# A change to a kernel

A Trainium2 kernel in raw Bass. Each change is traced through the code before it is run; then its result is given, and at the end why.

## The inputs

From the reference program:

~~~python
kernel_name = 'mk_vit_tower_postln_d1_tok_img768_r4_0dd60a'
~~~

The reference program's inputs, by name, type and shape:

~~~text
x: float32 [64, 224, 224, 3]
L0_tok_W: float32 [768, 192]
L0_tok_b: float32 [192]
L0_tok_class_token: float32 [192]
L0_tok_pos_emb: float32 [197, 192]
L0_attn_w_attn: float32 [192, 576]
L0_attn_b_attn: float32 [576]
L0_attn_w_proj: float32 [192, 192]
L0_attn_b_proj: float32 [192]
L0_ffn_Wg: float32 [192, 8]
L0_ffn_W1: float32 [8, 192, 1024]
L0_ffn_W2: float32 [8, 512, 192]
~~~

## The kernel

This version passes the check below. Parts that the changes do not touch are left out, as marked.

~~~python
from contextlib import ExitStack
import concourse.bass as bass
from concourse import mybir
F32 = mybir.dt.float32
F32R = mybir.dt.float32r
F16 = mybir.dt.float16
BF16 = mybir.dt.bfloat16
I32 = mybir.dt.int32
U32 = mybir.dt.uint32
ALU = mybir.AluOpType
ACT = mybir.ActivationFunctionType
AX = mybir.AxisListType
P = 128
B, T, C = 64, 197, 192
N = B * T
NH, HD = 12, 16
KT = 768 // P
C2 = C - P
CH = C // 2
NPAIR = B // 2
TI = T + 1
TP = 2 * TI
T1 = TI - P
STEPS = NH
NSTEP = NPAIR * STEPS
E, K2 = 8, 2
CX = E + C
WA = 4 * C + E
HID = 512
CAP = int(1.2 * N / E)
TILE3 = 3 * P
SEG = -(-CAP // TILE3) * TILE3
NSLOT = E * K2 * SEG
ROW = C + 2
FAR = 1.0e6
EPS = 1e-5
SCALE = HD ** -0.5
VW = HD + 1
HM = HID // P
WCOLS = 2 * 2 * HID + HM * C
NWORDS = 256
TRIES = 3
TILES = [(im, hf, im * TI + hf * P, T1 if hf else P) for im in range(2) for hf in range(2)]
REAL = [T - P if hf else P for _, hf, _, _ in TILES]
VW1 = CH + NH // 2
KV = 2 * NH * VW1
ROWS_QK = 3 * 2 * HD
LAG, LAG_PV = 9, 11
PIECES = [
    (0, 3, "MX1", 1), (1, 1, "QK0", 0), (2, 4, "PR1", 1), (3, 1, "QK1", 0), (4, 1, "QK2", 1),
    (6, 2, "MX0", 0), (7, 2, "V0", 0),
    (8, 3, "PR0", 1), (8, 2, "V1", 0), (9, 4, "RT", 0), (10, 2, "V2", 1), (11, 2, "V3", 0),
]
EMBED = {3: (0, 0), 4: (0, 2), 7: (0, 4), 9: (1, 0), 10: (1, 2), 11: (1, 4)}
ALL = ("E", 1, 2, 3, 4, 5)
FIRST = 6
def stages_of(i):
    return tuple(k for k in ALL if 0 <= (i + 1 if k == "E" else i - (k - 1)) < NPAIR)
def uses(bank, stages, before=None):
    names = [n for _, _, n, _ in PIECES]
    upto = names.index(before) if before else len(names)
    return sum(1 for _, st, _, b in PIECES[:upto] if b == bank and st in stages)
def uses_before(i, bank):
    if isinstance(i, int):
        return sum(uses(bank, stages_of(n)) for n in range(i))
    return i * uses(bank, ALL) + (uses_before(FIRST, bank) - FIRST * uses(bank, ALL))
def loop(eng, first, end):
    return eng.bass.Fori(first, end, engines=[eng.engine], hint_back_edge=True)
def run_bodies(eng, body):
    for i in range(FIRST):
        body(i, i // 2, i % 2, stages_of(i))
    with loop(eng, FIRST // 2, NPAIR // 2 - 1) as it:
        for par in range(2):
            body(it * 2 + par, it, par, ALL)
    for i in range(NPAIR - 2, NPAIR + 4):
        body(i, i // 2, i % 2, stages_of(i))
def wait(eng, sem, value):
    if not (isinstance(value, int) and value <= 0):
        eng.wait_ge(sem, value)
class Words:
    def __init__(self, eng, words):
        self.eng, self.words, self.n = eng, words, 0
    def wait(self, *waits):
        for sem, value in waits:
            wait(self.eng, sem, value)
        self.n += 1
        w = self.words
        self.eng.tensor_tensor(w[:, self.n:self.n + 1], w[:, 0:1], w[:, 0:1], ALU.add)
def is_step(n):
    return not isinstance(n, int) or 0 <= n < NSTEP
class Banks:
    def __init__(self, i, stages, full, drained):
        self.i, self.stages, self.full, self.drained = i, stages, full, drained
        self.bank = {name: b for _, _, name, b in PIECES}
    def pieces(self, step):
        return [name for s, st, name, _ in PIECES if s == step and st in self.stages]
    def count(self, name):
        b = self.bank[name]
        return uses_before(self.i, b) + uses(b, self.stages, name)
    def wait_free(self, eng, name):
        wait(eng, self.drained[self.bank[name]], self.count(name))
    def wait_full(self, eng, name):
        wait(eng, self.full[self.bank[name]], self.count(name) + 1)
    def is_drained(self, name):
        return self.drained[self.bank[name]], self.count(name) + 1
    def wait_drained(self, eng, name):
        wait(eng, *self.is_drained(name))
class Chain:
    def __init__(self, eng, sem, base):
        self.eng, self.sem, self.base, self.n = eng, sem, base, 0
    def mark(self, ins):
        self.n += 1
        return ins.then_inc(self.sem, 1)
    def sync(self):
        wait(self.eng, *self.last())
    def last(self):
        return self.sem, self.base + self.n
def repeat(ap, n):
    s = list(ap.shape)
    return ap.unsqueeze(1).broadcast_to([s[0], n] + s[1:])
def attention_block(nc, d):
    with ExitStack() as ctx:
        def sb(name, shape, dt):
            return ctx.enter_context(nc.sbuf_tensor(name, shape, dt))
        def sem(name):
            return ctx.enter_context(nc.semaphore(name))
        wtok_hi, wtok_lo = (sb(n, [P, KT, 2 * P], F32R) for n in ("wtok_hi", "wtok_lo"))
        wa_hi, wa_lo = sb("wa_hi", [P, 2, WA], F32R), sb("wa_lo", [P, 2, WA], F32R)
        wp, wpt = sb("wp", [CH, 2, CX], F32), sb("wp_turned", [CH, 2, C], F32)
        wg, wgc = sb("wg", [CH, 2, E], F32), sb("wg_centred", [CH, 2, E], F32)
        share, bpc = sb("share", [CH, P], F32), sb("bp_columns", [CH, 2], F32)
        bps = sb("bp_wide", [CH, 2, P], F32)
        bqk, bv = sb("bqk", [P, 3], F32), sb("bv", [CH, 2], F32)
        bvs = sb("bv_columns", [CH, 2, P], F32)
        bp, bres = sb("bp", [P, CX], F32), sb("bres", [P, CX], F32)
        postab, biastab = sb("postab", [P, 2, TI], F32), sb("biastab", [P, 2, TI], F32)
        addend = sb("addend", [P, 2, TI], F32)
        ident = sb("ident", [P, P], F32)
        masks = sb("masks", [P, 4, P], BF16)
        identb, maskb, onesb, lowb = (masks[:, n, :] for n in range(4))
        iota8, kbase = sb("iota8", [P, E], F32), sb("kbase", [P, 4, K2], F32)
        valid, tid = sb("valid", [P, 4], F32), sb("tid", [P, 4], F32)
        half = sb("half", [P, 4], F32)
        blank = sb("blank", [P, K2, TRIES, ROW], F32)
        zeros = sb("zeros", [P, C], F32)
        word_v, word_p = sb("word_v", [1, NWORDS], F32), sb("word_p", [1, NWORDS], F32)
        x = sb("x", [P, KT, TP], F32)
        x_hi, x_lo = (sb(n, [P, KT, TP], F32R) for n in ("x_hi", "x_lo"))
        ht = [sb(f"ht{n}", [P, TP], F32) for n in range(2)]
        h0_hi, h0_lo, h1 = ([sb(f"{n}_{m}", [P, TP], F32R) for m in range(2)]
                            for n in ("h0_hi", "h0_lo", "h1"))
        qk_hi = [sb(f"qk_hi{n}", [P, TP], F32R) for n in range(3)]
        qk_lo = [sb(f"qk_lo{n}", [P, TP], F32R) for n in range(3)]
        q = [sb(f"q{n}", [P, 2, 2, NH // 2, TI], F32R) for n in range(2)]
        k = [sb(f"k{n}", [P, 2, NH // 2, TI], F32R) for n in range(2)]
        vp = [sb(f"vp{n}", [P, KV], F32) for n in range(2)]
        wtok = vp[0][:, 0:KT * 2 * P].rearrange("p (a b) -> p a b", a=KT)
        raw = vp[1][:, 0:2 * WA]
        hres = [sb(f"hres{n}", [P, 4, CX], F32) for n in range(2)]
        rm = [sb(f"rm{n}", [P, 2, P], F32) for n in range(2)]
        nm = [sb(f"nm{n}", [P, TI], F32R) for n in range(2)]
        p32 = [sb(f"p32_{n}", [P, 2, TI + T1], F32) for n in range(3)]
        ysb = sb("ysb", [P, 2, TI], F32)
        rd, rb = sb("rd", [P, 2, TI], F32), sb("rb", [CH, 2, TI], F32)
        y = [sb(f"y{n}", [CH, 2, TI], F32) for n in range(2)]
        r = sb("r", [P, 4, CX], F32)
        stats, mv = sb("stats", [P, 4, 6], F32), sb("mv", [P, 4, 2], F32)
# ... lines 168 to 178 left out
        G = [ctx.enter_context(nc.psum_tensor(f"G{n}", [P, 512], F32)) for n in range(2)]
        Y = ctx.enter_context(nc.psum_tensor("Y", [P, 512], F32))
        EB = ctx.enter_context(nc.psum_tensor("EB", [P, 512], F32))
        S = [ctx.enter_context(nc.psum_tensor(f"S{n}", [P, 512], F32)) for n in range(2)]
        ST = [ctx.enter_context(nc.psum_tensor(f"ST{n}", [P, 512], F32)) for n in range(2)]
# ... lines 184 to 187 left out
        full = [sem("general0_full"), sem("general1_full")]
        drained = [sem("general0_drained"), sem("general1_drained")]
        s_x, s_xhi, s_xlo = sem("x_loaded"), sem("x_hi_part"), sem("x_split")
        s_ef, s_ed = sem("embedded"), sem("embedding_drained")
        s_hhi, s_hlo, s_qkhi = sem("h_hi_part"), sem("h_split"), sem("qk_hi_part")
        s_qkw = [sem("qk_stored0"), sem("qk_stored1")]
        s_qkr = [[sem(f"qk_spread{im}_{n}") for n in range(2)] for im in range(2)]
        s_s, s_m = sem("scores_full"), sem("max_ready")
        s_nmd = [sem("max_row0"), sem("max_row1")]
        s_st, s_exp, s_mask = sem("turned_scores_full"), sem("exp_ready"), sem("p_masked")
        s_vc, s_pv = sem("v_copied"), sem("pv_done")
        s_yc, s_rd, s_ym = sem("y_copied"), sem("reciprocal_ready"), sem("y_ready")
        s_rb = [sem("reciprocal_spread0"), sem("reciprocal_spread1")]
        s_d3 = sem("vector_step3")
        s_var, s_rstd = sem("variance_ready"), sem("rstd_ready")
        s_dif, s_ex = sem("gate_difference"), sem("gate_exp")
        s_x1, s_slot = sem("x1_ready"), sem("slots_ready")
        s_st1 = [sem("x1_stored0"), sem("x1_stored1")]
        s_sc = [sem("rows_scattered0"), sem("rows_scattered1")]
        s_avg, s_wg, s_wpg = sem("gate_average"), sem("gate_centred"), sem("gate_folded")
        loads = [(wpt, "wpt"), (wg, "wg"), (bpc, "bpc"), (bqk, "bqk"), (bv, "bv"), (bp, "bp"), (postab, "pos"),
                 (biastab, "bias"), (ident, "ident"), (masks, "masks"), (iota8, "iota8"),
                 (kbase, "kbase"), (valid, "valid"), (tid, "tid")]
        SETS = 13
        LISTS, RESULTS = E * K2, 8
        QW, QR = 6, 9
        def body_at(i):
            return Banks(i, stages_of(i) if isinstance(i, int) else ALL, full, drained)
        def score_step(s):
            idx = (s - LAG) % STEPS
            return idx // 6, idx % 6, 2 if s < LAG else 1
        def value_step(s):
            idx = (s - LAG_PV) % STEPS
            return idx // 6, idx % 6, 2 if s < LAG_PV else 1
        def parity(par, back):
            return par if back % 2 == 0 else 1 - par
        block = ctx.enter_context(nc.Block())
        @block.sync
        def _(sp):
            sp.dma_start(wtok, d["wtok"]).then_inc(s_w, 16)
            sp.dma_start(raw, d["raw"]).then_inc(s_w, 16)
            sp.dma_start(x[:], d["xt"][0]).then_inc(s_x, 16)
            sp.dma_start(wp[:, :, E:], d["wp"]).then_inc(s_w, 16)
# ... lines 231 to 234 left out
            def spread_reciprocal(u, grp):
                sp.wait_ge(s_rd, u + 1)
                src = rd[CH:VW1, grp, :].unsqueeze(1).broadcast_to([NH // 2, HD, TI])
                sp.dma_start(rb[:, grp, :], src).then_inc(s_rb[grp], 16)
            def store_qk(g, par, t):
                g.wait_drained(sp, f"QK{t}")
                for n, src in enumerate((qk_hi, qk_lo)):
                    dst = d["qk"][par, n, :, t * P:(t + 1) * P, :].rearrange("m p c -> p m c")
                    sp.dma_start(dst, src[t][:].bitcast(F32).rearrange("p (m c) -> p m c", m=2))\
                        .then_inc(s_qkw[par], 16)
            def spread_q(par, im):
                for b in range(2):
                    for c, hl in enumerate((0, 0, 1)):
                        row = 2 * HD * c + HD * b
                        src = d["qk"][par, hl, im, b * C // 2:(b + 1) * C // 2, :]
                        sp.dma_start(q[par][row:row + HD, im, b].bitcast(F32),
                                     src.rearrange("(p j) c -> p j c", p=HD)).then_inc(s_qkr[im][par], 16)
            def spread_k(par, im):
                for c, hl in enumerate((0, 1, 0)):
                    row = 2 * HD * c
                    src = d["qk"][par, hl, im, C:2 * C, :]
                    sp.dma_start(k[par][row:row + 2 * HD, im].bitcast(F32),
                                 src.rearrange("(p j) c -> p j c", p=2 * HD)).then_inc(s_qkr[im][par], 16)
            def body(i, turn, par, stages):
                g = body_at(i)
                for s in range(STEPS):
# ... lines 261 to 264 left out
                    if 1 in stages and s in (2, 4, 5):
                        if s == 2:
                            wait(sp, s_s, (i - 1) * STEPS)
                            sp.wait_ge(s_qset, 3)
                        store_qk(g, par, (2, 4, 5).index(s))
# ... lines 270 to 290 left out
        def _(pool):
# ... lines 292 to 300 left out
            def x_rest(p, t):
                pool.wait_ge(s_xhi, p * KT + (t + 1))
                pool.tensor_tensor(x_lo[:, t], x[:, t], x_hi[:, t].bitcast(F32), ALU.subtract)\
                    .then_inc(s_xlo, 1)
            for t in range(KT):
                x_rest(0, t)
            def body(i, turn, par, stages):
                for s in range(STEPS):
# ... lines 309 to 312 left out
                    if is_step(m):
                        b = s % 3
                        words.wait((s_exp, m + 1))
                        pool.affine_select(out=p32[b][:, :, 0:P], in_=p32[b][:, :, 0:P],
                                           compare_op=ALU.is_ge, fill=0.0, base=0,
# ... lines 318 to 324 left out
                    if s < 8 and 5 in stages:
                        p, o = i - 4, par
                        t, c = s // 2, s % 2
                        if s == 0:
                            words.wait((s_clear, 16 * LISTS), (s_slot, p + 1))
                        first = 2 if c == 0 else 0
                        pool.indirect_dma_start(
                            d["lists"][:, :],
                            bass.IndirectOffsetOnAxis(ap=slot[o][0:REAL[t], t, c:c + 1], axis=0),
                            pay[o][0:REAL[t], t, first:first + ROW], None,
                            bounds_check=NSLOT - 1, oob_is_err=False).then_inc(s_sc[o], 16)
                    if s < KT and "E" in stages:
                        x_rest(i + 1, s)
# ... lines 338 to 341 left out
        def _(act):
            act.wait_ge(s_blank, 2)
            act.wait_ge(s_w, 16 * (len(loads) + 3))
            act.activation(wtok_hi[:], wtok, ACT.Copy).then_inc(s_whi, 1)
            act.wait_ge(s_wg, 2)
            act.activation(wa_hi[:].rearrange("p a b -> p (a b)"), raw, ACT.Copy).then_inc(s_whi, 1)
            def x_round(p, t):
                act.activation(x_hi[:, t], x[:, t], ACT.Copy).then_inc(s_xhi, 1)
            act.wait_ge(s_x, 16)
            for t in range(KT):
                x_round(0, t)
            def clear(i, s):
                if isinstance(i, int) and i < 4 and s % 3 == 1:
                    n = 4 * i + s // 3
                    dst = d["lists"][n * SEG:(n + 1) * SEG, :].rearrange("(p a t) c -> p a (t c)", p=P,
                                                                         t=TRIES)
                    src = blank[:, n % K2].rearrange("p t c -> p (t c)")
                    act.dma_start(dst, repeat(src, SEG // P // TRIES)).then_inc(s_clear, 16)
                if isinstance(i, int) and i in (4, 5) and s % 3 == 1:
                    n, rows = 4 * (i - 4) + s // 3, K2 * N // P
                    a, b = n * rows // RESULTS, (n + 1) * rows // RESULTS
                    act.dma_start(d["y"].rearrange("(p t) c -> p t c", p=P)[:, a:b, :],
                                  repeat(zeros[:], b - a)).then_inc(s_yclear, 16)
            def body(i, turn, par, stages):
                g = body_at(i)
                for s in range(STEPS):
                    m = (i - 1) * STEPS + (s - LAG)
                    if s % 3 == 2 and is_step((i - 1) * STEPS + (s - 1) - LAG_PV):
# ... lines 370 to 373 left out
                        act.wait_ge(s_pv, (i - 1) * STEPS + (s - LAG_PV))
                        act.activation(ysb[0:VW1, grp, :], Y[0:VW1, 0:TI], ACT.Copy).then_inc(s_yc, 1)
                    if is_step(m):
                        b = s % 3
                        act.wait_ge(s_st, m + 1)
                        wait(act, s_pv, m - 2)
                        act.activation(p32[b][:, :, 0:TI], ST[0][:, 0:TP].rearrange("p (h c) -> p h c", h=2),
                                       ACT.Exp, scale=SCALE)
                        act.activation(p32[b][0:T1, :, TI:TI + T1],
                                       ST[1][0:T1, 0:2 * T1].rearrange("p (h c) -> p h c", h=2),
                                       ACT.Exp, scale=SCALE).then_inc(s_exp, 1)
                    if s == 0 and 1 in stages:
                        if not isinstance(i, int) or i >= 2:
                            body_at(i - 1).wait_drained(act, "V3")
                        for t in range(2):
                            act.wait_ge(s_ed, i * 2 + (t + 1))
                            act.activation((h0_hi, h1)[t][par][:], ht[t][:], ACT.Copy).then_inc(s_hhi, 1)
                    for name in g.pieces(s):
                        src = G[g.bank[name]]
                        if name[:2] == "QK":
                            t = int(name[2:])
                            if t == 0:
                                wait(act, s_qkw[1 - par], (turn + par) * (QW * 16))
                            g.wait_full(act, name)
                            act.activation(qk_hi[t][:], src[:, 0:TP], ACT.Identity,
                                           bias=bqk[:, t:t + 1]).then_inc(s_qkhi, 1)
                        elif name[:2] == "MX":
                            im = int(name[2])
                            g.wait_full(act, name)
                            wait(act, s_nmd[im], (i - 2 if im else i - 1) * 16)
                            act.activation(nm[im][0:NH, :], src[0:NH, 0:TI], ACT.Copy)\
                                .then_inc(drained[g.bank[name]], 1)
                            g.wait_drained(act, name)
                            dst = q[par if im else 1 - par][ROWS_QK:ROWS_QK + 1, im]
                            act.dma_start(dst.rearrange("o b j c -> o (b j) c").bitcast(F32),
                                          nm[im][0:NH, :].bitcast(F32)).then_inc(s_nmd[im], 16)
                        elif name[0] == "V":
                            t = int(name[1])
                            im, hf, _, rows = TILES[t]
                            g.wait_full(act, name)
                            if t < 2:
                                wait(act, s_pv, (i - 2) * STEPS + 6)
                            else:
                                wait(act, s_pv, (i - 2) * STEPS + 12)
                            dst = bass.AP(vp[im], hf * NH * VW1,
                                          [[KV, rows], [6 * VW1, 2], [VW1 + HD, 6], [1, HD]])
                            act.activation(dst, src[0:rows, 0:C].rearrange("p (g h e) -> p g h e", g=2, h=6),
                                           ACT.Copy).then_inc(s_vc, 1)
                        elif name == "RT":
                            act.wait_ge(s_dif, i - 2)
                            act.activation(ex[:], dif[:], ACT.Exp).then_inc(s_ex, 1)
                    if s < KT and "E" in stages:
# ... lines 426 to 437 left out
        def _(pe):
            pe.wait_ge(s_w, 16 * (len(loads) + 3))
            pe.wait_ge(s_set, SETS)
            for f in range(2):
                mm = pe.matmul(G[0][:, 0:E], share[:], wg[:, f, :], start=(f == 0), stop=(f == 1))
            mm.then_inc(s_avg, 1)
            pe.wait_ge(s_wg, 2)
            for h in range(2):
                for f in range(2):
                    mm = pe.matmul(G[1][0:CH, h * E:(h + 1) * E], wpt[:, f, h * CH:(h + 1) * CH], wgc[:, f, :],
                                   start=(f == 0), stop=(f == 1))
            mm.then_inc(s_wpg, 1)
            pe.wait_ge(s_const, 4)
            for f in range(2):
                pe.matmul(G[1][:, 0:CX], bvs[:, f, :], wp[:, f, :], start=(f == 0), stop=False)
            for f in range(2):
                mm = pe.matmul(G[1][:, 0:E], bps[:, f, :], wgc[:, f, :], start=False, stop=(f == 1))
            mm.then_inc(s_bias, 1)
            pe.wait_ge(s_wsplit, 1)
            def five(out, lhs, rhs):
                for n in range(5):
                    mm = pe.matmul(out, lhs[n], rhs[n], start=(n == 0), stop=(n == 4))
                return mm
            def embed(p, ft, k0):
                if ft == 0:
                    pe.wait_ge(s_xlo, p * KT + (k0 + 2))
                if k0 == 0:
                    wait(pe, s_ed, p * 2 + ft)
                w = slice(ft * P, (ft + 1) * P)
                for t in (k0, k0 + 1):
                    for c, (wt, xp) in enumerate(((wtok_hi, x_hi), (wtok_lo, x_hi), (wtok_hi, x_lo))):
                        mm = pe.matmul(EB[:, 0:TP], wt[:, t, w], xp[:, t],
                                       start=(t == 0 and c == 0), stop=(t == KT - 1 and c == 2))
                if k0 == KT - 2:
                    mm.then_inc(s_ef, 1)
            for ft in range(2):
                for k0 in range(0, KT, 2):
                    embed(0, ft, k0)
            def turned_scores(im, j, qt, kt):
                rows = slice(0, ROWS_QK + 1)
                pe.matmul(ST[0][:, 0:TP], kt[rows, im, j, 0:P], qt[rows, im, :, j, :],
                          start=True, stop=True)
                return pe.matmul(ST[1][0:T1, 0:2 * T1], kt[rows, im, j, P:TI], qt[rows, im, :, j, P:TI],
                                 start=True, stop=True)
            def scores(im, j, qt, kt):
                rows = slice(0, ROWS_QK)
                for b in range(2):
                    pe.matmul(S[1][0:T1, b * TI:(b + 1) * TI], qt[rows, im, b, j, P:TI],
                              kt[rows, im, j, :], start=(b == 0), stop=False)
                    pe.matmul(S[0][:, b * P:(b + 1) * P], qt[rows, im, b, j, 0:P],
                              kt[rows, im, j, 0:P], start=(b == 0), stop=False)
                pe.matmul(S[0][:, 0:2 * P], identb, repeat(maskb, 2), start=False, stop=True)
                own = S[1][0:T1, 0:TP].rearrange("p (h c) -> p h c", h=2)[:, :, P:TI]
                return pe.matmul(own, identb[0:T1, 0:T1], repeat(maskb[0:T1, 0:T1], 2), start=False, stop=True)
            def values(im, j, b):
                for hh in range(2):
                    h = 2 * j + hh
                    v0 = vp[im][:, h * VW1:(h + 1) * VW1]
                    v1 = vp[im][0:T1, (NH + h) * VW1:(NH + h + 1) * VW1]
                    pe.matmul(Y[0:VW1, 0:TI], v0, p32[b][:, hh, 0:TI],
                              start=(h % 6 == 0), stop=False)
                    mm = pe.matmul(Y[0:VW1, P:TI], v1, p32[b][0:T1, hh, TI:TI + T1],
                                   start=False, stop=(h % 6 == 5))
                return mm
            def body(i, turn, par, stages):
                g = body_at(i)
                for s in range(STEPS):
                    n = (i - 1) * STEPS + s
                    if is_step(n - LAG):
                        im, j, back = score_step(s)
                        pr = parity(par, back)
                        if j == 0:
                            pe.wait_ge(s_nmd[im], (i - back + 1) * 16)
                        wait(pe, s_exp, n - LAG)
                        turned_scores(im, j, q[pr], k[pr]).then_inc(s_st, 1)
                    if 2 in stages:
                        if s % 6 == 0:
                            pe.wait_ge(s_qset, 3)
                            pe.wait_ge(s_qkr[s // 6][1 - par], (turn + par) * (QR * 16))
                        wait(pe, s_m, n)
                        scores(s // 6, s % 6, q[1 - par], k[1 - par]).then_inc(s_s, 1)
                    if is_step(n - LAG_PV):
                        im, j, back = value_step(s)
# ... lines 521 to 528 left out
                    for name in g.pieces(s):
                        b = g.bank[name]
                        if name[:2] == "MX":
                            im = int(name[2])
                            pe.wait_ge(s_m, (i - 1) * STEPS + (0 if im else 6))
                            g.wait_free(pe, name)
                            pe.transpose(G[b][:, 0:P], rm[im][:, 0, :], ident[:])
# ... lines 536 to 561 left out
                        elif name[:2] == "PR":
# ... lines 563 to 565 left out
                            for hf in range(2):
                                rows, col = T1 if hf else P, hf * P
                                for f in range(2):
                                    mm = pe.matmul(G[b][0:rows, hf * CX:(hf + 1) * CX],
                                                   y[im][:, f, col:col + rows], wp[:, f, :],
                                                   start=(f == 0), stop=(f == 1))
                            mm.then_inc(full[b], 1)
                        elif name == "RT":
                            pe.wait_ge(s_dif, i - 2)
# ... lines 575 to 586 left out
        def _(dve):
# ... lines 588 to 592 left out
            dve.wait_ge(s_w, 16 * (len(loads) + 3))
            dve.tensor_tensor(addend[:], postab[:], biastab[:], ALU.add).then_inc(s_const, 1)
            dve.tensor_copy(bvs[:], bv[:].unsqueeze(2).broadcast_to([CH, 2, P])).then_inc(s_const, 1)
            dve.tensor_copy(bps[:], bpc[:].unsqueeze(2).broadcast_to([CH, 2, P])).then_inc(s_const, 1)
            dve.wait_ge(s_avg, 1)
            gates = raw.rearrange("p (a b) -> p a b", a=2)[:, :, 3 * C:3 * C + E]
            dve.tensor_tensor(gates, gates, repeat(G[0][:, 0:E], 2), ALU.subtract).then_inc(s_wg, 1)
            dve.tensor_tensor(wgc[:], wg[:], repeat(G[0][0:CH, 0:E], 2), ALU.subtract).then_inc(s_wg, 1)
            dve.wait_ge(s_wpg, 1)
            dve.tensor_copy(wp[:, :, 0:E], G[1][0:CH, 0:2 * E].rearrange("p (a b) -> p a b", a=2))\
# ... lines 603 to 608 left out
            dve.wait_ge(s_bias, 1)
            dve.tensor_tensor(bres[:], G[1][:, 0:CX], bp[:], ALU.add).then_inc(s_const, 1)
            dve.wait_ge(s_wsplit, 1)
            for n in range(2):
# ... lines 613 to 617 left out
            dve.wait_ge(s_const, 5)
            words = Words(dve, word_v)
            D3 = 24
            def embedded(p, t):
                dve.wait_ge(s_ef, p * 2 + (t + 1))
                wait(dve, s_hlo, p * 2)
                dve.scalar_tensor_tensor(
                    out=ht[t][:].rearrange("p (a b) -> p a b", a=2),
                    in0=EB[:, 0:TP].rearrange("p (a b) -> p a b", a=2),
                    scalar=1.0 / 255.0, in1=repeat(addend[:, t], 2),
                    op0=ALU.mult, op1=ALU.add).then_inc(s_ed, 1)
            embedded(0, 0)
            embedded(0, 1)
            def body(i, turn, par, stages):
                g = body_at(i)
                p = i - 3
                ch = Chain(dve, s_d3, p * D3)
                pb = pay[1 - par]
                for s in range(STEPS):
                    n = (i - 1) * STEPS + s
                    if 2 in stages:
                        im, j = s // 6, s % 6
                        if j == 0:
                            if im:
                                wait(dve, s_nmd[1], (i - 2) * 16)
                            else:
                                wait(dve, s_nmd[0], (i - 1) * 16)
                        dve.wait_ge(s_s, n + 1)
                        dve.tensor_reduce(rm[im][:, 0, j:j + 7:6],
                                          S[0][:, 0:2 * P].rearrange("p (h c) -> p h c", h=2),
                                          AX.X, ALU.max, negate=True)
                        dve.tensor_reduce(rm[im][0:T1, 1, j:j + 7:6],
                                          S[1][0:T1, 0:TP].rearrange("p (h c) -> p h c", h=2),
                                          AX.X, ALU.max, negate=True).then_inc(s_m, 1)
                    if s % 3 == 1 and is_step(n - LAG_PV - 3):
                        im, j, back = value_step((s - 3) % STEPS)
                        back = back if s >= 3 else 3 if s == 1 else back
                        grp = j // 3
                        u = (i - back) * 4 + (2 * im + grp)
                        dve.wait_ge(s_rb[grp], ((i - back) * 2 + (im + 1)) * 16)
                        if grp == 0:
                            if im:
                                prev = body_at(i - 1)
                                if "PR1" in [nm_ for _, st, nm_, _ in PIECES if st in prev.stages]:
                                    prev.wait_drained(dve, "PR1")
                            else:
                                prev = body_at(i - 1)
                                if "PR0" in [nm_ for _, st, nm_, _ in PIECES if st in prev.stages]:
                                    prev.wait_drained(dve, "PR0")
                        dve.tensor_tensor(y[im][:, grp, :], ysb[0:CH, grp, :], rb[:, grp, :],
                                          ALU.mult).then_inc(s_ym, 1)
                    if s % 3 == 2 and is_step(n - LAG_PV - 1):
                        im, j, back = value_step(s - 1)
                        grp = j // 3
                        u = (i - back) * 4 + (im * 2 + grp)
# ... lines 673 to 683 left out
                    for name in g.pieces(s):
                        b = g.bank[name]
                        src = G[b]
                        if name[:2] == "QK":
                            t = int(name[2])
                            dve.wait_ge(s_qkhi, i * 3 + (t + 1))
                            dve.scalar_tensor_tensor(
                                out=qk_lo[t][:], in0=src[:, 0:TP], scalar=bqk[:, t:t + 1],
                                in1=qk_hi[t][:].bitcast(F32), op0=ALU.add, op1=ALU.subtract)\
                                .then_inc(drained[b], 1)
                        elif name[0] == "V":
# ... lines 695 to 697 left out
                            dve.tensor_tensor(hres[1 - par][0:rows, t, :], src[0:rows, C:C + CX],
                                              bres[0:rows, :], ALU.add).then_inc(drained[b], 1)
                        elif name[:2] == "PR":
                            im = int(name[2])
# ... lines 702 to 710 left out
                            if name == "PR1":
# ... lines 712 to 715 left out
                                ch.mark(ins)
                                words.wait(ch.last())
                                for t in range(4):
                                    ins = dve.bn_aggr(mv[:, t, :], stats[:, t, :])
# ... lines 720 to 739 left out
                    if s == 6 and 4 in stages:
                        words.wait(ch.last())
                        for t in range(4):
                            ins = dve.max(top[:, t, :], r[:, t, 0:E])
                        ch.mark(ins)
                        words.wait(ch.last())
                        for t in range(4):
                            ins = dve.max_index(topi[:, t, :], top[:, t, :], r[:, t, 0:E])
# ... lines 748 to 800 left out
def expert_block(nc, d):
    CPE = K2 * SEG // TILE3
    NC2 = 2 * CPE
    W1C = 2 * 2 * HID
    with ExitStack() as ctx:
        def sb(name, shape, dt):
            return ctx.enter_context(nc.sbuf_tensor(name, shape, dt))
        def sem(name):
            return ctx.enter_context(nc.semaphore(name))
        ident = sb("e_ident", [P, P], F32)
# ... lines 811 to 815 left out
        rows = [sb(f"rows{n}", [P, 3, ROW], F32) for n in range(2)]
# ... lines 817 to 828 left out
        XT = [ctx.enter_context(nc.psum_tensor(f"XT{n}", [P, 512], F32)) for n in range(2)]
        UP = [ctx.enter_context(nc.psum_tensor(f"UP{n}", [P, 512], F32)) for n in range(2)]
        GT = [ctx.enter_context(nc.psum_tensor(f"GT{n}", [P, 512], F32)) for n in range(2)]
        Y = [ctx.enter_context(nc.psum_tensor(f"Y{n}", [P, 512], F32)) for n in range(2)]
# ... lines 833 to 842 left out
        def layout(cc):
            return (0, C, C + 1) if cc % CPE < CPE // 2 else (2, 0, 1)
        def weight_piece(j):
            if j < 8:
                w = W1C // 8
                return slice(j * w, (j + 1) * w), (j // 4, slice(j % 4 * w, (j % 4 + 1) * w))
            m = (j - 8) * (HM // 2)
            return slice(W1C + m * C, W1C + (m + HM // 2) * C), slice(m, m + HM // 2)
        def parts(j, e):
            cols, to = weight_piece(j)
            src = raw[e][:, cols]
            if j < 8:
                return src, w1_hi[e][:, to[0], to[1]], w1_lo[e][:, to[0], to[1]]
            return src.rearrange("p (m c) -> p m c", c=C), w2[e][:, to, 0, :], w2[e][:, to, 1, :]
        block = ctx.enter_context(nc.Block())
        @block.sync
        def _(sp):
            sp.dma_start(ident[:], d["ident"]).then_inc(s_id, 16)
            for e in range(2):
                sp.dma_start(raw[e][:], d["wexp"][e]).then_inc(s_raw[e], 16)
# ... lines 863 to 876 left out
        def _(pool):
# ... lines 878 to 884 left out
            def scatter(it, cc, t):
                n = 3 * cc + t
                words.wait((s_yout, it * (3 * NC2) + (n + 1)))
                q = 3 * (cc % 2) + t
                pool.indirect_dma_start(
                    d["y"][:, :], bass.IndirectOffsetOnAxis(ap=target[cc % 4][:, t:t + 1], axis=0),
                    yout[q][:], None, bounds_check=K2 * N - 1, oob_is_err=False)\
                    .then_inc(s_out[q], 16)
            def columns_twice(it, cc):
                q, (x0, _, _) = cc % 2, layout(cc)
                words.wait((s_rows[q], it * (NC2 // 2 * 16) + 16 * (cc // 2 + 1)),
                      (s_xt, it * NC2 + max(cc - 1, 0)))
                pool.tensor_copy(twice[q][:].rearrange("p t (a b) -> p t a b", a=2),
                                 rows[q][:, :, x0 + P:x0 + C].unsqueeze(2).broadcast_to([P, 3, 2, C2]))\
                    .then_inc(s_twice, 1)
            with loop(pool, 0, E // 2) as it:
                columns_twice(it, 0)
                for cc in range(NC2):
# ... lines 903 to 905 left out
                    if j == 0:
                        pool.wait_ge(s_raw[e], (it + (1 if e else 2)) * 16)
                    words.wait((s_ug, it * (4 * NC2) + 4 * cc))
                    src, hi, _ = parts(j, e)
                    pool.tensor_copy(hi, src).then_inc(s_whi, 1)
# ... lines 911 to 918 left out
        def _(pe):
            pe.wait_ge(s_id, 16)
            def turn_rows(it, cc):
                x0, _, _ = layout(cc)
                pe.wait_ge(s_rows[cc % 2], it * (NC2 // 2 * 16) + 16 * (cc // 2 + 1))
                for t in range(3):
                    pe.transpose(XT[0][:, t * P:(t + 1) * P], rows[cc % 2][:, t, x0:x0 + P], ident[:])
                pe.wait_ge(s_twice, it * NC2 + (cc + 1))
                for t in range(3):
                    mm = pe.transpose(XT[1][:, t * P:(t + 1) * P], twice[cc % 2][:, t, :], ident[:])
                mm.then_inc(s_xt, 1)
            def first(it, cc, m):
                n, q, e = 4 * cc + m, cc % 2, cc // CPE
# ... lines 932 to 939 left out
                for bank, c in ((GT[m % 2], HID + m * P), (UP[m % 2], m * P)):
                    w = slice(c, c + P)
                    for k, (a, b) in enumerate(((w1_hi[e][:, 0, w], x0_hi[q]), (w1_hi[e][:, 0, w], x0_lo[q]),
                                                (w1_lo[e][:, 0, w], x0_hi[q]), (w1_hi[e][:, 1, w], x1[q]),
                                                (w1_lo[e][:, 1, w], x1[q]))):
                        mm = pe.matmul(bank[:, 0:TILE3], a, b[:], start=(k == 0), stop=(k == 4))
                mm.then_inc(s_ug, 1)
            def second(it, cc, t):
                n, q, e = 3 * cc + t, cc % 2, cc // CPE
# ... lines 949 to 956 left out
                for m in range(HM):
                    def wide():
                        return pe.matmul(y[:, 0:2 * C], a_hi[q][:, m, c],
                                         w2[e][:, m].rearrange("p a b -> p (a b)"),
                                         start=(m == 0), stop=(m == HM - 1))
# ... lines 962 to 964 left out
                    if m == HM - 1:
                        mm = wide()
                mm.then_inc(s_y, 1)
            with loop(pe, 0, E // 2) as it:
                turn_rows(it, 0)
# ... lines 970 to 979 left out
        def _(act):
            def rows_hi(it, cc):
                act.wait_ge(s_xt, it * NC2 + (cc + 1))
                act.activation(x0_hi[cc % 2][:], XT[0][:, 0:TILE3], ACT.Copy).then_inc(s_xhi, 1)
                act.activation(x1[cc % 2][:], XT[1][:, 0:TILE3], ACT.Copy).then_inc(s_xhi, 1)
            def y_lo(it, cc, t):
                n = 3 * cc + t
                act.wait_ge(s_y, it * (3 * NC2) + (n + 1))
                act.activation(ylo[n % 2][:], Y[n % 2][:, C:2 * C], ACT.Copy,
                               scale=wt[cc % 4][:, t:t + 1]).then_inc(s_ylo, 1)
            def hidden_hi(it, cc, m):
                act.wait_ge(s_a, it * (4 * NC2) + (4 * cc + m + 1))
                act.activation(a_hi[cc % 2][:, m], a32[m % 2][:], ACT.Copy).then_inc(s_ahi, 1)
            with loop(act, 0, E // 2) as it:
                rows_hi(it, 0)
# ... lines 995 to 1008 left out
        def _(dve):
            def split_piece(k, j, e):
                dve.wait_ge(s_whi, k)
                src, hi, lo = parts(j, e)
                dve.tensor_tensor(lo, src, hi.bitcast(F32), ALU.subtract).then_inc(s_wlo, 1)
# ... lines 1014 to 1030 left out
            def y_out(it, cc, t):
                n, q = 3 * cc + t, 3 * (cc % 2) + t
                dve.wait_ge(s_ylo, it * (3 * NC2) + (n + 1))
                dve.wait_ge(s_out[q], it * (NC2 // 2 * 16) + 16 * (cc // 2)) if cc >= 2 else \
                    dve.wait_ge(s_out[q], it * (NC2 // 2 * 16))
                dve.scalar_tensor_tensor(out=yout[q][:], in0=Y[n % 2][:, 0:C], scalar=wt[cc % 4][:, t:t + 1],
                                         in1=ylo[n % 2][:], op0=ALU.mult, op1=ALU.add).then_inc(s_yout, 1)
            def hidden_lo(it, cc, m):
                dve.wait_ge(s_ahi, it * (4 * NC2) + (4 * cc + m + 1))
                dve.tensor_tensor(a_lo[cc % 2][:, m], a32[m % 2][:], a_hi[cc % 2][:, m].bitcast(F32),
                                  ALU.subtract).then_inc(s_alo, 1)
            with loop(dve, 0, E // 2) as it:
                rows_lo(it, 0)
                for cc in range(NC2):
                    for m in range(HM):
                        dve.wait_ge(s_alo, it * (4 * NC2) + max(4 * cc + m - 1, 0))
                        dve.wait_ge(s_gate, it * (4 * NC2) + (4 * cc + m + 1))
                        dve.tensor_tensor(a32[m % 2][:], UP[m % 2][:, 0:TILE3], gate[m % 2][:], ALU.mult)\
# ... lines 1049 to 1059 left out
def last_block(nc, d, out):
    TPP = 6
    NB = 4
    NCH = N // (P * TPP) // NB * NB
    REST = N - NCH * P * TPP
    RT = 5
    RP = REST // RT
    assert RP * RT == REST and RP <= P
    with ExitStack() as ctx:
        def sb(name, shape, dt):
            return ctx.enter_context(nc.sbuf_tensor(name, shape, dt))
        def sem(name):
            return ctx.enter_context(nc.semaphore(name))
# ... lines 1073 to 1086 left out
        def views(ap, first):
            return ap[first:first + NCH * P * TPP, :].rearrange("(n p t) c -> n p t c", p=P, t=TPP)
        def rest(ap, first):
            return ap[first + N - REST:first + N, :].rearrange("(p t) c -> p t c", t=RT)
        x_v, y0_v, y1_v, out_v = (views(ap, f) for ap, f in
                                  ((d["x1"], 0), (d["y"], 0), (d["y"], N), (out, 0)))
        def chunks(eng, body):
            for c in range(NB):
                body(c, 0, c, P, TPP)
            with loop(eng, 1, NCH // NB) as it:
                for q in range(NB):
                    body(it * NB + q, it, q, P, TPP)
            body(NCH, NCH // NB, 0, RP, RT)
        @block.sync
        def _(sp):
            def body(c, turn, q, rows, t):
                wait(sp, s_o, c - (NB - 1))
                for dst, v, ap, f in ((a, x_v, d["x1"], 0), (y0, y0_v, d["y"], 0), (y1, y1_v, d["y"], N)):
                    src = v[c] if rows == P else rest(ap, f)
                    sp.dma_start(dst[q][0:rows, 0:t, :], src).then_inc(s_in[q], 16)
            chunks(sp, body)
        @block.gpsimd
        def _(pool):
# ... lines 1110 to 1112 left out
            def power(c, q, rows, t):
                pool.wait_ge(s_var, c + 1)
                wait(pool, s_o, c - (NB - 1))
                pool.tensor_tensor(rstd[q][0:rows, 0:t], var[q][0:rows, 0:t], half[0:rows, 0:t],
                                   ALU.pow).then_inc(s_rstd, 1)
            def body(c, turn, q, rows, t):
                pool.wait_ge(s_in[q], (turn + 1) * 48)
                pool.tensor_tensor(a[q][0:rows, 0:t], a[q][0:rows, 0:t], y0[q][0:rows, 0:t],
                                   ALU.add).then_inc(s_sum, 1)
                if not isinstance(c, int) or c:
                    power(c - 1, (q - 1) % NB, P, TPP)
# ... lines 1124 to 1126 left out
        def _(dve):
            words = Words(dve, word_v)
            dve.wait_ge(s_half, 2)
            def turned_mean(c, q, rows, t):
                dve.wait_ge(s_rstd, c + 1)
                dve.scalar_tensor_tensor(out=shift[q][0:rows, 0:t], in0=mv[q][0:rows, 0:t, 0], scalar=-1.0,
                                         in1=rstd[q][0:rows, 0:t], op0=ALU.mult, op1=ALU.mult)\
                    .then_inc(s_shift, 1)
            def body(c, turn, q, rows, t):
                dve.wait_ge(s_sum, c + 1)
                dve.tensor_tensor(a[q][0:rows, 0:t], a[q][0:rows, 0:t], y1[q][0:rows, 0:t],
                                  ALU.add).then_inc(s_all, 1)
                dve.wait_ge(s_all, c + 1)
                for n in range(t):
                    ins = dve.bn_stats(stats[q][0:rows, n, :], a[q][0:rows, n, :])
                ins.then_inc(s_stat, 1)
                if not isinstance(c, int) or c:
                    turned_mean(c - 1, (q - 1) % NB, P, TPP)
                words.wait((s_stat, c + 1), (s_o, c - (NB - 1)))
                for n in range(t):
                    ins = dve.bn_aggr(mv[q][0:rows, n, :], stats[q][0:rows, n, :])
# ... lines 1148 to 1155 left out
            def body(c, turn, q, rows, t):
                wait(act, s_st[q], turn * 16)
                act.wait_ge(s_shift, c + 1)
                for n in range(t):
                    ins = act.activation(o[q][0:rows, n, :], a[q][0:rows, n, :], ACT.Identity,
                                         bias=shift[q][0:rows, n:n + 1], scale=rstd[q][0:rows, n:n + 1])
                ins.then_inc(s_o, 1)
                act.wait_ge(s_o, c + 1)
                dst = out_v[c] if rows == P else rest(out, 0)
                act.dma_start(dst, o[q][0:rows, 0:t, :]).then_inc(s_st[q], 16)
# ... lines 1166 to 1168 left out
def build(nc, d, out):
    d = dict(d)
    d["qk"] = nc.dram_tensor("qk_features", [2, 2, 2, 2 * C, TI], F32).ap()
    d["x1"] = nc.dram_tensor("x1_tokens", [N, C], F32).ap()
    d["lists"] = nc.dram_tensor("expert_lists", [NSLOT, ROW], F32).ap()
    d["y"] = nc.dram_tensor("expert_results", [K2 * N, C], F32).ap()
    attention_block(nc, d)
    expert_block(nc, d)
    last_block(nc, d, out)
def kernel(x, L0_tok_W, L0_tok_b, L0_tok_class_token, L0_tok_pos_emb, L0_attn_w_attn,
# ... lines 1179 to 1184 left out
    ins = {}
    px = np.asarray(x).reshape(B, 14, 16, 14, 16, 3).transpose(2, 4, 5, 0, 1, 3)
    px = px.reshape(KT, P, NPAIR, 2, T - 1)
    xt = np.zeros((NPAIR, P, KT, 2, TI), f32)
    xt[..., 1:T] = px.transpose(2, 1, 0, 3, 4)
    ins["xt"] = xt.reshape(NPAIR, P, KT, TP)
    twice = np.concatenate([np.arange(C), np.arange(P, C)])
    ins["wtok"] = np.asarray(L0_tok_W)[:, twice].reshape(KT, P, 2 * P).transpose(1, 0, 2)
    def feature_tiles(w):
        return np.stack([w[:P], np.concatenate([w[P:], w[P:]])], axis=1)
    def halves(w):
        return w.reshape(2, CH, -1).transpose(1, 0, 2)
    by_row = np.arange(C).reshape(NH // 2, 2 * HD).T.ravel()
    order = np.concatenate([by_row, C + by_row, 2 * C + np.arange(C)])
    wa, ba = np.asarray(L0_attn_w_attn)[:, order], np.asarray(L0_attn_b_attn)[order]
    wa = np.concatenate([wa, np.asarray(L0_ffn_Wg), np.eye(C, dtype=f32)], axis=1)
    ins["raw"] = feature_tiles(wa).reshape(P, -1)
    ins["wp"] = halves(np.asarray(L0_attn_w_proj))
    ins["wpt"] = halves(np.asarray(L0_attn_w_proj).T)
    ins["bqk"] = ba[:2 * C].reshape(3, P).T
    ins["bv"] = ba[2 * C:].reshape(2, CH).T
    bp = np.asarray(L0_attn_b_proj)
    ins["bpc"] = bp.reshape(2, CH).T
    ins["bp"] = np.broadcast_to(np.concatenate([np.zeros(E, f32), bp]), (P, CX))
    def image_columns(t):
        full = np.zeros((C, TI), f32)
        full[:, :T] = t.T
        return feature_tiles(full)
    ins["pos"] = image_columns(np.asarray(L0_tok_pos_emb))
    ins["bias"] = image_columns(np.concatenate([np.asarray(L0_tok_class_token)[None],
                                                np.broadcast_to(np.asarray(L0_tok_b), (T - 1, C))]))
    wg = np.asarray(L0_ffn_Wg)
    ins["wg"] = halves(wg)
    w1, w2 = np.asarray(L0_ffn_W1), np.asarray(L0_ffn_W2)
    wexp = np.stack([np.concatenate([
        feature_tiles(w1[e % E]).reshape(P, -1),
        w2[e % E].reshape(HM, P, C).transpose(1, 0, 2).reshape(P, -1)], axis=1) for e in range(E + 2)])
    ins["wexp"] = wexp
    n = np.arange(P)
    ins["ident"] = np.eye(P, dtype=f32)
    ins["masks"] = np.stack([np.eye(P), np.where(n[None] > n[:, None], -1e30, 0.0), np.ones((P, P)),
                             n[:, None] < n[None]], axis=1).astype(bf16)
    ins["iota8"] = np.broadcast_to(np.arange(E, dtype=f32), (P, E))
    ins["kbase"] = np.broadcast_to(np.arange(K2, dtype=f32) * SEG, (P, 4, K2))
    ins["valid"] = np.stack([n < r for r in REAL], axis=1).astype(f32)
    ins["tid"] = np.stack([im * T + hf * P + n for im, hf, _, _ in TILES], axis=1).astype(f32)
    nc = bacc.Bacc("TRN2", target_bir_lowering=False, num_devices=1)
    arrays, d = {}, {}
    for name, value in ins.items():
        arrays[f"in_{name}"] = np.ascontiguousarray(value)
        d[name] = nc.dram_tensor(f"in_{name}", value.shape, mybir.dt.from_np(value.dtype),
                                 kind="ExternalInput").ap()
    out = nc.dram_tensor("out", [N, C], F32, kind="ExternalOutput").ap()
    build(nc, d, out)
    r = run_bass_kernel_spmd(nc, [arrays], core_ids=[0])
    return r.results[0]["out"].reshape(B, T, C)
~~~

## The check

Each version is built for the chip and then run in the instruction-level simulator with its race detector on. The run must end, and the outputs must be finite and agree with the reference within bounds. A version can fail by a data race, a semaphore race, a deadlock, NaN or inf, wrong values, a read of memory that it has not written, or a refusal by the build. The simulator fills memory that was never written with NaN and refuses most reads of bytes that still belong to an earlier tile.

## Change 1, to the kernel above

~~~diff
--- before.py
+++ after.py
@@ -34,6 +34,7 @@
 ROW = C + 2
 FAR = 1.0e6
 EPS = 1e-5
+LOW = -3.0e38
 SCALE = HD ** -0.5
 VW = HD + 1
 HM = HID // P
@@ -136,8 +137,9 @@
         postab, biastab = sb("postab", [P, 2, TI], F32), sb("biastab", [P, 2, TI], F32)
         addend = sb("addend", [P, 2, TI], F32)
         ident = sb("ident", [P, P], F32)
-        masks = sb("masks", [P, 4, P], BF16)
-        identb, maskb, onesb, lowb = (masks[:, n, :] for n in range(4))
+        masks = sb("masks", [P, 2, P], BF16)
+        onesb, lowb = (masks[:, n, :] for n in range(2))
+        later, masked = sb("later", [P, 2 * P], F32), sb("masked", [P, TI], F32)
         iota8, kbase = sb("iota8", [P, E], F32), sb("kbase", [P, 4, K2], F32)
         valid, tid = sb("valid", [P, 4], F32), sb("tid", [P, 4], F32)
         half = sb("half", [P, 4], F32)
@@ -206,7 +208,7 @@
         s_sc = [sem("rows_scattered0"), sem("rows_scattered1")]
         s_avg, s_wg, s_wpg = sem("gate_average"), sem("gate_centred"), sem("gate_folded")
         loads = [(wpt, "wpt"), (wg, "wg"), (bpc, "bpc"), (bqk, "bqk"), (bv, "bv"), (bp, "bp"), (postab, "pos"),
-                 (biastab, "bias"), (ident, "ident"), (masks, "masks"), (iota8, "iota8"),
+                 (biastab, "bias"), (ident, "ident"), (masks, "masks"), (later, "later"), (iota8, "iota8"),
                  (kbase, "kbase"), (valid, "valid"), (tid, "tid")]
         SETS = 13
         LISTS, RESULTS = E * K2, 8
@@ -401,7 +403,7 @@
                             im = int(name[2])
                             g.wait_full(act, name)
                             wait(act, s_nmd[im], (i - 2 if im else i - 1) * 16)
-                            act.activation(nm[im][0:NH, :], src[0:NH, 0:TI], ACT.Copy)\
+                            act.activation(nm[im][0:NH, :], src[0:NH, 0:TI], ACT.Copy, scale=-1.0)\
                                 .then_inc(drained[g.bank[name]], 1)
                             g.wait_drained(act, name)
                             dst = q[par if im else 1 - par][ROWS_QK:ROWS_QK + 1, im]
@@ -483,12 +485,10 @@
                 rows = slice(0, ROWS_QK)
                 for b in range(2):
                     pe.matmul(S[1][0:T1, b * TI:(b + 1) * TI], qt[rows, im, b, j, P:TI],
-                              kt[rows, im, j, :], start=(b == 0), stop=False)
-                    pe.matmul(S[0][:, b * P:(b + 1) * P], qt[rows, im, b, j, 0:P],
-                              kt[rows, im, j, 0:P], start=(b == 0), stop=False)
-                pe.matmul(S[0][:, 0:2 * P], identb, repeat(maskb, 2), start=False, stop=True)
-                own = S[1][0:T1, 0:TP].rearrange("p (h c) -> p h c", h=2)[:, :, P:TI]
-                return pe.matmul(own, identb[0:T1, 0:T1], repeat(maskb[0:T1, 0:T1], 2), start=False, stop=True)
+                              kt[rows, im, j, :], start=(b == 0), stop=(b == 1))
+                    mm = pe.matmul(S[0][:, b * P:(b + 1) * P], qt[rows, im, b, j, 0:P],
+                                   kt[rows, im, j, 0:P], start=(b == 0), stop=(b == 1))
+                return mm
             def values(im, j, b):
                 for hh in range(2):
                     h = 2 * j + hh
@@ -642,13 +642,18 @@
                                 wait(dve, s_nmd[1], (i - 2) * 16)
                             else:
                                 wait(dve, s_nmd[0], (i - 1) * 16)
-                        dve.wait_ge(s_s, n + 1)
-                        dve.tensor_reduce(rm[im][:, 0, j:j + 7:6],
-                                          S[0][:, 0:2 * P].rearrange("p (h c) -> p h c", h=2),
-                                          AX.X, ALU.max, negate=True)
-                        dve.tensor_reduce(rm[im][0:T1, 1, j:j + 7:6],
-                                          S[1][0:T1, 0:TP].rearrange("p (h c) -> p h c", h=2),
-                                          AX.X, ALU.max, negate=True).then_inc(s_m, 1)
+                        words.wait((s_s, n + 1))
+                        for b in range(2):
+                            col = b * (NH // 2) + j
+                            dve.tensor_tensor_reduce(
+                                out=masked[:, 0:P], in0=S[0][:, b * P:(b + 1) * P], in1=later[:, P:2 * P],
+                                scale=1.0, scalar=LOW, op0=ALU.add, op1=ALU.max,
+                                accum_out=rm[im][:, 0, col:col + 1])
+                            ins = dve.tensor_tensor_reduce(
+                                out=masked[0:T1, :], in0=S[1][0:T1, b * TI:(b + 1) * TI],
+                                in1=later[0:T1, 0:TI], scale=1.0, scalar=LOW, op0=ALU.add, op1=ALU.max,
+                                accum_out=rm[im][0:T1, 1, col:col + 1])
+                        ins.then_inc(s_m, 1)
                     if s % 3 == 1 and is_step(n - LAG_PV - 3):
                         im, j, back = value_step((s - 3) % STEPS)
                         back = back if s >= 3 else 3 if s == 1 else back
@@ -1222,8 +1227,9 @@
     ins["wexp"] = wexp
     n = np.arange(P)
     ins["ident"] = np.eye(P, dtype=f32)
-    ins["masks"] = np.stack([np.eye(P), np.where(n[None] > n[:, None], -1e30, 0.0), np.ones((P, P)),
-                             n[:, None] < n[None]], axis=1).astype(bf16)
+    ins["masks"] = np.stack([np.ones((P, P)), n[:, None] < n[None]], axis=1).astype(bf16)
+    ins["later"] = np.concatenate([np.zeros((P, P), f32),
+                                   np.where(n[None] > n[:, None], -1e30, 0.0).astype(f32)], axis=1)
     ins["iota8"] = np.broadcast_to(np.arange(E, dtype=f32), (P, E))
     ins["kbase"] = np.broadcast_to(np.arange(K2, dtype=f32) * SEG, (P, 4, K2))
     ins["valid"] = np.stack([n < r for r in REAL], axis=1).astype(f32)
~~~

### Trace

1. The diff, hunk by hunk.
   - `LOW = -3.0e38` is added.
   - `masks` shrinks from four planes to two, and `identb` and `maskb` vanish. `later` [128,256] and `masked` [128,198], both F32, appear.
   - `(later, "later")` joins `loads`.
   - The MX copy into `nm` gains `scale=-1.0`.
   - `scores` loses two mask matmuls on banks S[0] and S[1]. Its stop flags move, and the returned matmul changes.
   - The vector reduction becomes four `tensor_tensor_reduce` instructions that write `masked` and `rm`. The plain wait on `s_s` becomes `words.wait`.
   - The host arrays `masks` and `later` follow.

2. Does the extra load upset `s_w`? The printed waits use `16 * (len(loads) + 3)`. The length goes from 14 to 15, so the threshold goes from 272 to 288. The additional DMA supplies 16. Vector has `dve.wait_ge(s_w, 16 * (len(loads) + 3))` before every body, so `later` is present before its first read. The host key `"later"` becomes `d["later"]` through `for name, value in ins.items()`, with shape [128,256] on both sides. The loading loop itself is left out, but the list remains its count.

3. Do the surviving mask planes keep their contents? Before, planes 2 and 3 were ones and `n[:, None] < n[None]`. Now planes 0 and 1 hold exactly these, and the unpacking names them `onesb, lowb`. Both printed users of `identb` and `maskb` are deleted. Another user in an omitted routing line cannot be seen, and none is assumed.

4. PSUM groups in `scores`. With b=0, S[1][0:70, 0:198] starts and S[0][:, 0:128] starts. With b=1, S[1] columns 198:396 and S[0] columns 128:256 follow with `start=False, stop=True`.
   - Would b=1 add stale sums? The Trainium skill's PSUM page states that the first matmul clears the written-bits of the whole bank over the quadrants it touches. Columns 198:396 therefore have clear bits and are overwritten. The same holds for S[0], whose start covers all four quadrants.
   - S[1] touches 70 rows, so it covers three quadrants, and b=1 writes the same three.
   - Each bank has one group, so the interleaving clears nothing across groups.

5. Completion of the scores. The returned `mm` is the b=1 write of S[0], issued after the b=1 write of S[1]. The TensorE page says matmuls complete in program order, so `s_s` covers all four. At n=0, vector waits for 1. At n=13 it waits for 14. At the last n=383 it waits for 384. Tensor waits `wait(pe, s_m, n)` before overwriting S, and `ins.then_inc(s_m, 1)` sits on the last of the four reductions. The count per step stays one, so every `s_m` threshold keeps its meaning, the MX waits included.

6. Are the operands legal? Each reduction has one PSUM input (S) and one SBUF input (`later`), within the PSUM page's limit of one PSUM tensor input. Outputs are SBUF F32. All start at partition 0. Shapes:
   - in0 [128,128], `later[:, P:2 * P]` [128,128], out [128,128].
   - in0 [70,198], `later[0:T1, 0:TI]` [70,198], out [70,198].
   Two-source VectorE operations accept this at 1×. `accum_out` is [128,1] or [70,1].

7. Mask values. For queries 0..127, `later[:, 128:256]` holds -1e30 where key > query. For queries 128..197, columns 0..127 are zero and columns 128..197 of `later` hold mask columns 0..69, which aligns with key 128+c against query 128+n. This matches the former matmul on `[:, :, P:TI]`. A score plus -1e30 is finite. LOW is -3.0e38, below every sum and inside the fp32 range. The diagonal is never masked, so the maximum is a real score.

8. Columns of `rm`. The old slice `j:j + 7:6` named columns j and j+6. The new `col = b * (NH // 2) + j` gives j and 6+j. For j=0 these are 0 and 6; for j=5 they are 5 and 11. Twelve columns per image are filled as before, and rows 70..127 of plane 1 remain as initialised. The sign was negative through `negate=True`; now `rm` is positive and `scale=-1.0` negates at `nm`. No other printed reader of `rm` exists beyond the transpose. The negated maximum rounds to the same magnitude in F32R.

9. Readers of `rm` on tensor. MX0 waits `s_m` at (i-1)·12+6, set after all four reductions of step 5. The overwrite by the next image's columns is held behind `s_nmd`: plain waits precede j==0. For i=2 and im=0, the value is 16, the first row store. These waits are untouched.

10. Is `masked` a race? Four back-to-back vector writes overlap: columns 0:128 on all partitions, then 0:198 on 70 partitions, then both again. No instruction reads `masked`. The vector engine's queue is strict FIFO, and the VectorE page describes a pipeline in which an output flush stands between operations; its warning concerns a read after a write, and no such read exists here. The bytes that matter go to distinct `rm` columns. The next step is behind a wait on `s_s`, which depends on `s_m` from step n-1. Whether the detector objects to write-after-write on a single engine is what the Trainium skill does not say. Every `Words` call takes a fresh column, a reminder that this point may matter. It stays open as the main risk.

11. The word column budget. `words.wait` now runs once per step with stage 2. Emitted bodies with stage 2 are i=1..5, two in the loop, and i=30..32, ten in all, so 120 words are added. `NWORDS` is 256 with column 0 as source. The other printed vector words sit in stage 4: three per body over about ten emitted bodies, and omitted lines may hold more. Up to 135 fit beside the 120, or about thirteen per emitted body. `D3 = 24` marks bounds the chain, and several operations share a mark or may use `ch.sync`. The total cannot be formed, because those lines are left out.

12. Does `words.wait` order the first reduction? The wait blocks the vector sequencer, then the tiny add is issued, then the reductions follow in queue order. The S reads come after the wait. The addition reads `w[:, 0:1]`, set up for the passing words too.

13. Space. `later` adds 1024 bytes, `masked` 792, and `masks` frees 512, so growth is 1304 bytes per partition. Printed buffers reach about 200,800 bytes, and lines 168 to 178 hold `pay` and small ones. The total cannot be formed; the growth is small against the about 212,800 usable bytes.

14. Precision. The mask used to be added in PSUM and is now added in fp32. On unmasked keys both add zero. Only a stabilising maximum is affected, and it cancels in the softmax ratio.

15. Weighing. Values, thresholds, PSUM bits and operand rules close. What remains is the repeated write of `masked` on one in-order engine, the riskiest new access, never read and bracketed by `ins.then_inc(s_m, 1)` and the next `s_s` wait. After it come the unseen word total and unseen space. The forecast is a pass, with a race report as the most likely alternative.

Verdict before the run: it passes the check (chance of passing: 66 in 100).

### Result

The version failed with a data race.

~~~text
RaceCondition: Single-core race (core 0)
WRITE(masked) without proper synchronization with prior op WRITE(masked) which is DVE instruction #28, but this WRITE is only synchronized with DVE instructions through #25.
Prior Instruction I-6098 : DVE TENSOR_TENSOR_REDUCE_ADD_MAX out=[dt.float32@masked_set:[[198, 128], [1, 128]], dt.float32@rm0_set:[[256, 128], [1, 1]]] in=[dt.float32@S0_set:[[512, 128], [1, 128]], dt.float32@later_set+128:[[256, 128], [1, 128]], -300000000000000000000000000000000000000, 1] isa_opcode=174 verify=True op_name=TENSOR_TENSOR_REDUCE_ADD_MAX rd1_en=True subdim=0 shape=CustomDveShape.TTSS imm2=0.0 row=1 perf_max=0 stateful=False 
Current Instruction I-6099 : DVE TENSOR_TENSOR_REDUCE_ADD_MAX out=[dt.float32@masked_set:[[198, 70], [1, 198]], dt.float32@rm0_set+128:[[256, 70], [1, 1]]] in=[dt.float32@S1_set:[[512, 70], [1, 198]], dt.float32@later_set:[[256, 70], [1, 198]], -300000000000000000000000000000000000000, 1] isa_opcode=174 verify=True op_name=TENSOR_TENSOR_REDUCE_ADD_MAX rd1_en=True subdim=0 shape=CustomDveShape.TTSS imm2=0.0 row=1 perf_max=0 stateful=False 
~~~

## Trying a fix

Step 10 left this open: I-6098 (#28) writes `masked[:, 0:P]`, and I-6099 writes `masked[0:T1, :]` over it while synchronized only through #25. Later `b` writes repeat it. Each needs separate result bytes or a completion wait; writing over its own spent S slice supplies the former without SBUF.

~~~diff
--- before.py
+++ after.py
@@ -140,5 +140,5 @@
         masks = sb("masks", [P, 2, P], BF16)
         onesb, lowb = (masks[:, n, :] for n in range(2))
-        later, masked = sb("later", [P, 2 * P], F32), sb("masked", [P, TI], F32)
+        later = sb("later", [P, 2 * P], F32)
         iota8, kbase = sb("iota8", [P, E], F32), sb("kbase", [P, 4, K2], F32)
         valid, tid = sb("valid", [P, 4], F32), sb("tid", [P, 4], F32)
@@ -647,9 +647,10 @@
                             col = b * (NH // 2) + j
                             dve.tensor_tensor_reduce(
-                                out=masked[:, 0:P], in0=S[0][:, b * P:(b + 1) * P], in1=later[:, P:2 * P],
+                                out=S[0][:, b * P:(b + 1) * P], in0=S[0][:, b * P:(b + 1) * P],
+                                in1=later[:, P:2 * P],
                                 scale=1.0, scalar=LOW, op0=ALU.add, op1=ALU.max,
                                 accum_out=rm[im][:, 0, col:col + 1])
                             ins = dve.tensor_tensor_reduce(
-                                out=masked[0:T1, :], in0=S[1][0:T1, b * TI:(b + 1) * TI],
+                                out=S[1][0:T1, b * TI:(b + 1) * TI], in0=S[1][0:T1, b * TI:(b + 1) * TI],
                                 in1=later[0:T1, 0:TI], scale=1.0, scalar=LOW, op0=ALU.add, op1=ALU.max,
                                 accum_out=rm[im][0:T1, 1, col:col + 1])
~~~

The four outputs occupy disjoint S slices, and each instruction covers exactly its own input. Tensor's `wait(pe, s_m, n)` already protects both banks before the next `start=True`. SBUF shrinks by 792 bytes, and word and semaphore counts stay unchanged. The new risks are support for an in-place F32 PSUM output in this reduction and a hidden numerical or race fault. Neither has visible evidence against it, so a pass is favoured. Chance of passing: 82 in 100.

The patched version passed the check.

The run confirms that four disjoint in-place S outputs are race-free in the check and keep the results right; the patched version was not run on a chip. The patch cures the overlap and adds no wait. It gives up the unmasked scores in S, which no printed line reads afterwards, and the scratch tile. No run tested the S[0] and S[1] hunks separately. Separate scratch bytes for each write, or a completion wait between the writes, would be other ways to mend it.

## Why change 1 failed

The checker's rule decides: a vector write must be synchronised with an earlier overlapping write, even when both are on the vector engine. Before the change, the two `tensor_reduce` instructions wrote disjoint planes of `rm` and had no scratch output, so they needed no wait between them. By the code, only the checker objects: no printed instruction reads `masked`, and the maxima go to distinct `rm` columns.

The trace in hindsight. Step 10 went wrong. It listed the overlapping writes, then leaned on "strict FIFO" and on "No instruction reads `masked`", and left the detector's view open while the forecast became a pass. Queue order was taken to serve as synchronisation, and a missing reader to excuse a write-after-write. Neither had been shown.

The printed code pointed the other way. `Words.wait` does `self.n += 1` and writes a fresh column each time, though no printed line reads those columns. The new `out=` operand put several unwaited vector writes of one step on the same bytes.

The cross-step part of step 10 holds: `s_s` at n+1 implies `s_m` at n. The patched version relies on that chain for its writes to S and passed with no added wait.

Step 13's "about 200,800" is low: the printed SBUF buffers come to 201,036 bytes per partition before the change and 202,340 with it. This has no bearing on the fault. Step 11's 120 added words are right.

To carry over. When a change replaces a reduction by an instruction that also writes an elementwise result, compare that scratch operand across back-to-back instructions on the engine. In this checker, overlapping writes by two vector instructions are a race unless a wait or an explicit drain before the later write covers the earlier one, even if nothing reads the scratch.
